# A change to a kernel

A Trainium2 kernel in Tile for eight cores. Each change is traced through the code before it is run; then its result is given, and at the end why.

## The inputs

From the reference program:

~~~python
kernel_name = 'mk_xattn_ffn_d2_seqx_r4_a006cb'
~~~

The reference program's inputs, by name, type and shape, before any split over the cores:

~~~text
x: bfloat16 [4, 512, 512]
ctx_1024: bfloat16 [4, 512, 256]
fside_BxSx2_0: bfloat16 [4, 512, 2]
L0_xattn_Wq: bfloat16 [128, 256]
L0_xattn_bq: bfloat16 [128]
L0_xattn_Wk: bfloat16 [128, 256]
L0_xattn_bk: bfloat16 [128]
L0_ffn_gate_w: bfloat16 [8, 512]
L0_ffn_gate_proj: bfloat16 [8, 352, 512]
L0_ffn_up_proj: bfloat16 [8, 352, 512]
L0_ffn_down_proj: bfloat16 [8, 512, 352]
L1_xattn_Wq: bfloat16 [512, 512]
L1_xattn_Wkv: bfloat16 [256, 1024]
L1_xattn_Wout: bfloat16 [512, 512]
L1_xattn_bout: bfloat16 [512]
L1_ffn_Wg: bfloat16 [1408, 512]
L1_ffn_Wu: bfloat16 [1408, 512]
L1_ffn_Wd: bfloat16 [512, 1408]
L1_ffn_Wr: bfloat16 [8, 512]
L1_ffn_Ag: bfloat16 [8, 16, 512]
L1_ffn_Bg: bfloat16 [8, 1408, 16]
L1_ffn_Au: bfloat16 [8, 16, 512]
L1_ffn_Bu: bfloat16 [8, 1408, 16]
L1_ffn_Ad: bfloat16 [8, 16, 1408]
L1_ffn_Bd: bfloat16 [8, 512, 16]
~~~

## The kernel

This version passes the check below. Parts that the changes do not touch are left out, as marked.

~~~python
import numpy as np
import concourse.bass as bass
from concourse import mybir
BF = mybir.dt.bfloat16
FH = mybir.dt.float16
F32 = mybir.dt.float32
U32 = mybir.dt.uint32
A = mybir.AluOpType
AF = mybir.ActivationFunctionType
X = mybir.AxisListType.X
EPS = 1e-5
CORES = [list(range(8))]
FO = (0, 128, 224)
def input_shard_spec():
    return {
        "x": (("core_a", "core_b"), "hbm", None),
        "ctx_1024": (("core_a", "core_b"), None, None),
        "fside_BxSx2_0": (("core_a", "core_b"), None, None),
    }
def _const_table():
    f = 10000.0 ** (-np.arange(4, dtype=np.float64) / 4)
    fk = np.tile(np.concatenate([f, f]), (128, 1))
    iota8 = np.tile(np.arange(8), (128, 1))
    rows = (np.arange(128) >= 32).astype(np.float32)[:, None]
    return np.concatenate([fk, iota8, rows, np.eye(128)], axis=1).astype(np.float32)
def _slot_table():
    slots = np.tile(np.arange(128) - 1000.0, (128, 1))
    before = np.triu(np.ones((128, 128)), 1)
    return np.concatenate([slots, before], axis=1).astype(np.float16)
def kernel(tc, ins, outs):
    nc = tc.nc
    V, S, G, T, D = nc.vector, nc.scalar, nc.gpsimd, nc.tensor, nc.sync
    from contextlib import ExitStack
    es = ExitStack()
    with es:
        cst = es.enter_context(tc.sbuf_pool(name="cst", bufs=1))
        wrk = es.enter_context(tc.sbuf_pool(name="wrk", bufs=2))
# ... lines 38 to 40 left out
        def ct(shape, dt, name):
            return cst.tile(shape, dt, name=name)
        PB = {"s": 3, "gu": 2, "acc": 1, "aacc": 1, "av": 1}
        def bank(tag, name, shape=None, dt=F32):
            return ps.tile(shape or [128, 512], dt, name=name, tag=tag, bufs=PB[tag])
        RB = {"pe": 6, "rp": 2, "l12": 2, "l3": 2, "l4": 2}
        def r1k(name, tag, dt=FH, shape=None):
            return wrk.tile(shape or [128, 512], dt, name=name, tag=tag, bufs=RB[tag])
        TB = {"lT12": 4, "lT3": 2, "lT4": 4}
        ET = mybir.EngineType
        xt = [ct([128, 512], BF, f"xt{t}") for t in range(2)]
        tab = ct([128, 145], F32, "tab")
        bqk = ct([128, 2], BF, "bqk")
# ... lines 54 to 60 left out
        slots, before = tab2[:, 0:128], tab2[:, 128:256]
# ... lines 62 to 70 left out
        S.dma_start(out=bqk[:, 1:2], in_=ins["L0_xattn_bk"].rearrange("(p o) -> p o", o=1))
        S.dma_start(out=xt[0][:], in_=ins["x"][0, 0:128, :])
        S.dma_start(out=xt[1][:], in_=ins["x"][0, 128:256, :])
        S.dma_start(out=tab[:], in_=tab_d[:, :])
        S.dma_start(out=tab2[:], in_=tab2_d[:, :])
# ... lines 76 to 87 left out
        iota8 = tab[:, 8:16]
        rowm = tab[:, 16:17]
        identF = tab[:, 17:145]
        rw = ct([16, 512], BF, "rw")
        wkv = wrk.tile([128, 2, 1024], BF, name="wkv", tag="wkvo", bufs=1)
# ... lines 93 to 101 left out
        bnat = [
            cst.tile([128, 8, 176], BF, name="bgn"),
            cst.tile([128, 8, 176], BF, name="bun"),
            cst.tile([128, 8, 64], BF, name="bdn"),
        ]
        for c in range(4):
            r = slice(c * 704, (c + 1) * 704)
            q = slice(c * 1024, (c + 1) * 1024)
            gT.append(w0w.tile([128, 4, 704], BF, name=f"gT{c}"))
            uT.append(w0w.tile([128, 4, 704], BF, name=f"uT{c}"))
            d01.append(w0w.tile([128, 2, 1024], BF, name=f"d01_{c}"))
            d2.append(w0w.tile([128, 1, 1024], BF, name=f"d2_{c}"))
# ... lines 114 to 132 left out
        def rope_angles():
            V.tensor_tensor(
                out=ang[:, 1].rearrange("p j (c h) -> p j c h", c=2),
                in0=pos[:].unsqueeze(3).to_broadcast([128, 6, 2, 4]),
                in1=fk[:].unsqueeze(1).to_broadcast([128, 6, 2, 4]),
                op=A.mult,
            )
            V.tensor_scalar_add(ang[:, 0], ang[:, 1], float(np.pi / 2))
            MAGIC = 12582912.0
            V.tensor_scalar(
                out=kk1[:], in0=ang[:], scalar1=float(1 / (2 * np.pi)), scalar2=MAGIC, op0=A.mult, op1=A.add
            )
            V.tensor_scalar(
                out=kk1[:], in0=kk1[:], scalar1=MAGIC, scalar2=float(-2 * np.pi), op0=A.subtract, op1=A.mult
            )
            V.tensor_tensor(out=kk1[:], in0=kk1[:], in1=ang[:], op=A.add)
        def rope_tables():
            S.activation(out=sc[:], in_=kk1[:], func=AF.Sin)
            G.tensor_copy(C16[:], sc[:, 0].unsqueeze(3).to_broadcast([128, 6, 8, 2]))
            G.tensor_scalar(out=nS8[:], in0=sc[:, 1], scalar1=-1.0, scalar2=None, op0=A.mult)
        def ln_sums(src, nm):
            st = wrk.tile([128, 6], F32, name="st_" + nm, tag="st_" + nm, bufs=1)
            V.bn_stats(out=st[:], in_=src)
            return st
        def ln_stats(src, nm, st=None):
            st = st or ln_sums(src, nm)
            mv = wrk.tile([128, 2], F32, name="mv_" + nm, tag="mv_" + nm, bufs=1)
            ve = wrk.tile([128, 1], F32, name="ve_" + nm, tag="ve_" + nm, bufs=1)
            rs = wrk.tile([128, 1], F32, name="rs_" + nm, tag="rs_" + nm, bufs=1)
            V.bn_aggr(out=mv[:], in_=st[:])
            V.tensor_scalar_add(ve[:], mv[:, 1:2], EPS)
            G.tensor_tensor(out=rs[:], in0=ve[:], in1=mhalf[:], op=A.pow)
            return mv, rs
        def ln_apply(src, dst, stats):
            mv, rs = stats
            V.tensor_scalar(out=dst, in0=src, scalar1=mv[:, 0:1], scalar2=rs[:], op0=A.subtract, op1=A.mult)
        def layernorm(src, dst, nm):
            ln_apply(src, dst, ln_stats(src, nm))
        def top2(lg, nm):
            t8 = wrk.tile([128, 8], F32, name="t8" + nm, tag="t8" + nm[0])
            ix = wrk.tile([128, 8], U32, name="ix" + nm, tag="ix" + nm[0])
            ixf = wrk.tile([128, 2], F32, name="ixf" + nm, tag="ixf" + nm[0])
            oh = wrk.tile([128, 2, 8], F32, name="oh" + nm, tag="oh" + nm[0])
            V.max(out=t8[:], in_=lg)
            V.max_index(out=ix[:], in_max=t8[:], in_values=lg)
            V.tensor_copy(ixf[:], ix[:, 0:2])
            for s in range(2):
                V.tensor_scalar(out=oh[:, s, :], in0=iota8, scalar1=ixf[:, s : s + 1], scalar2=None, op0=A.is_equal)
            return t8, oh
        def transposed(src, nm, tag, eng, ltag):
            p = bank(tag, "tp" + nm, [128, 4, 128], FH)
            for k in range(4):
                T.transpose(p[:, k, :], src[:, k * 128 : (k + 1) * 128], identH[:])
            dst = wrk.tile([128, 4, 128], FH, name="lT" + nm, tag=ltag, bufs=TB[ltag])
            if eng is S:
                S.copy(dst[:], p[:])
            else:
                V.tensor_copy(dst[:], p[:])
            return dst
        gates = {}
        def gate_act(pg, F, tanh, key):
            g = gates[key] = wrk.tile([128, 2, 128], FH, name="ga", tag="ga", bufs=6)
            S.activation(
                out=g[:, 0:F], in_=pg[:, 0, 0:F], func=AF.Tanh if tanh else AF.Silu, scale=0.5 if tanh else 1.0
            )
        def gate_mul(pg, F, tanh, key):
            g = gates.pop(key)
            if tanh:
                V.scalar_tensor_tensor(
                    out=g[:, 0:F], in0=g[:, 0:F], scalar=1.0, in1=pg[:, 0, 0:F], op0=A.add, op1=A.mult
                )
            return g
        xr = [ct([128, 512], F32, f"xr{t}") for t in range(2)]
        l2T = []
        TANH = {(1, 0): False, (1, 1): False}
        CAP = 128
        marks, keys, tws = [], [], []
        selT = ct([128, 2, 8, 128], FH, "selT")
        flag0 = ct([1, 1], U32, "flag0")
        def select(kh, t, e4):
            es_ = slice(4 * e4, 4 * e4 + 4)
            V.tensor_tensor(
                out=selb[:, 0, t, es_],
                in0=slots.unsqueeze(1).to_broadcast([128, 4, 128]),
                in1=kh[:, es_].unsqueeze(2).to_broadcast([128, 4, 128]),
                op=A.is_equal,
            )
        def route0(t):
            p = bank("gu", "rt", [128, 8])
            for k in range(4):
                T.matmul(p[:], lhsT=l2T[t][:, k, :], rhs=rwT[:, k, 0:8], start=k == 0, stop=k == 3)
            yield
            lg = wrk.tile([128, 8], F32, name="lg", tag="lg")
            V.tensor_copy(lg[:], p[:])
            t8, oh = top2(lg[:], f"r{t}")
            m = wrk.tile([128, 8], FH, name="m", tag="m")
            marks.append(m)
            V.tensor_tensor(out=m[:], in0=oh[:, 0, :], in1=oh[:, 1, :], op=A.add)
            yield
            p = bank("gu", "sl", [128, 8])
            T.matmul(p[:], lhsT=before, rhs=m[:], start=True, stop=t == 0)
            if t:
                T.matmul(p[:], lhsT=one[:].to_broadcast([128, 128]), rhs=marks[0][:], start=False, stop=True)
                pc = bank("gu", "cn", [1, 8])
                for i in range(2):
                    T.matmul(pc[:], lhsT=one[:], rhs=marks[i][:], start=i == 0, stop=i == 1)
            yield
            kf = wrk.tile([128, 8], F32, name="kf", tag="kf")
            kh = wrk.tile([128, 8], FH, name="kh", tag="kh")
            keys.append(kf)
            V.scalar_tensor_tensor(out=kh[:], in0=m[:], scalar=-1000.0, in1=p[:], op0=A.mult, op1=A.add)
            select(kh, t, 0)
            yield
            select(kh, t, 1)
            if t:
                cmax = wrk.tile([1, 1], F32, name="cmax", tag="cmax")
                V.tensor_reduce(out=cmax[:], in_=pc[:], axis=X, op=A.max)
                V.tensor_scalar(out=flag0[:], in0=cmax[:], scalar1=float(CAP), scalar2=None, op0=A.is_gt)
            yield
            V.tensor_copy(kf[:], kh[:])
            w2 = wrk.tile([128, 2], F32, name="w2", tag="w2")
            ee = wrk.tile([128, 1], F32, name="ee", tag="ee")
            V.tensor_tensor(out=ee[:], in0=t8[:, 0:1], in1=t8[:, 1:2], op=A.subtract)
            S.activation(out=ee[:], in_=ee[:], func=AF.Tanh, scale=0.5)
            yield
            for k, sg in ((0, 0.5), (1, -0.5)):
                V.tensor_scalar(out=w2[:, k : k + 1], in0=ee[:], scalar1=sg, scalar2=0.5, op0=A.mult, op1=A.add)
            tw = wrk.tile([128, 8], F32, name="tw", tag="tw")
            twh = wrk.tile([128, 8], FH, name="twh", tag="twh")
            tws.append(tw)
            V.tensor_scalar(out=tw[:], in0=oh[:, 0, :], scalar1=w2[:, 0:1], scalar2=None, op0=A.mult)
            V.scalar_tensor_tensor(out=tw[:], in0=oh[:, 1, :], scalar=w2[:, 1:2], in1=tw[:], op0=A.mult, op1=A.add)
            V.tensor_copy(twh[:], tw[:])
            G.tensor_tensor(
                out=selb[:, 1, t],
                in0=selb[:, 0, t],
                in1=twh[:].unsqueeze(2).to_broadcast([128, 8, 128]),
                op=A.mult,
            )
            yield
        def slots_T(t):
            p = bank("gu", "selp", [128, 8, 128], FH)
            for e in range(8):
                T.transpose(p[:, e, :], selb[:, 1, t, e, :], identH[:])
            (S.copy if t else V.tensor_copy)(selT[:, t], p[:])
        def dispatch(e4):
            for d in range(4):
                p = bank("s" if d < 3 else "gu", "xg")
                for t in range(2):
                    T.matmul(
                        p[:],
                        lhsT=l2[t][:, d * 128 : (d + 1) * 128],
                        rhs=selb[:, 0, t, 4 * e4 : 4 * e4 + 4, :].rearrange("p e s -> p (e s)"),
                        start=t == 0,
                        stop=t == 1,
                    )
                (S.copy if d % 2 else V.tensor_copy)(
                    xg[:, 4 * e4 : 4 * e4 + 4, d, :], p[:].rearrange("p (e s) -> p e s", e=4)
                )
                yield
        def overflow():
            f = nc.values_load(flag0[0:1, 0:1], engines=(ET.PE, ET.DVE, ET.Activation))
            with tc.If(f > 0):
                for e in range(8):
                    sl = r1k("osl", "pe", FH, [128, 2, 2, 128])
                    for t in range(2):
                        k2 = wrk.tile([128, 1], F32, name="k2", tag="k2")
                        V.tensor_scalar_add(k2[:], keys[t][:, e : e + 1], -float(CAP))
                        V.tensor_scalar(out=sl[:, 0, t], in0=slots, scalar1=k2[:], scalar2=None, op0=A.is_equal)
                        V.tensor_scalar(
                            out=sl[:, 1, t], in0=sl[:, 0, t], scalar1=tws[t][:, e : e + 1], scalar2=None, op0=A.mult
                        )
                    p = bank("s", "ox", [128, 4, 128])
                    for d in range(4):
                        for t in range(2):
                            T.matmul(
                                p[:, d, :],
                                lhsT=l2[t][:, d * 128 : (d + 1) * 128],
                                rhs=sl[:, 0, t],
                                start=t == 0,
                                stop=t == 1,
                            )
                    xe = r1k("oxe", "pe", FH, [128, 4, 128])
                    V.tensor_copy(xe[:], p[:])
                    p = bank("s", "oT", [128, 2, 128], FH)
                    for t in range(2):
                        T.transpose(p[:, t, :], sl[:, 1, t], identH[:])
                    slT = r1k("oslT", "pe", FH, [128, 2, 128])
                    V.tensor_copy(slT[:], p[:])
                    y = bank("gu", "oy")
                    for c in range(3):
                        f0 = (e % 2) * 352 + FO[c]
                        pg = bank("s", "ogu", [128, 2, 128])
                        for gi, w in ((0, gT), (1, uT)):
                            for d in range(4):
                                T.matmul(
                                    pg[:, gi, :],
                                    lhsT=w[e // 2][:, d, f0 : f0 + 128],
                                    rhs=xe[:, d, :],
                                    start=d == 0,
                                    stop=d == 3,
                                )
                        g = wrk.tile([128, 2, 128], FH, name="ga", tag="ga", bufs=6)
                        S.activation(out=g[:, 0], in_=pg[:, 0], func=AF.Silu)
                        h = wrk.tile([128, 2, 128], BF, name="hw", tag="hw", bufs=4)
                        V.scalar_tensor_tensor(
                            out=h[:, 0], in0=pg[:, 1], scalar=rowm if c == 2 else 1.0, in1=g[:, 0], op0=A.mult, op1=A.mult
                        )
                        T.matmul(y[:], lhsT=h[:, 0], rhs=down_w(e, c), start=c == 0, stop=c == 2)
                    ye = r1k("oye", "pe", BF)
                    V.tensor_copy(ye[:], y[:])
                    for t in range(2):
                        y = bank("gu", "oo")
                        T.matmul(y[:], lhsT=slT[:, t], rhs=ye[:], start=True, stop=True)
                        V.tensor_tensor(out=xr[t][:], in0=y[:], in1=xr[t][:], op=A.add)
        Kx = ct([128, 8, 512], FH, "Kx")
        Vx = ct([128, 4, 32, 17], BF, "Vx")
        Qz = []
        krx = [ct([128, 32, 32], FH, f"krx{j}") for j in range(2)]
        qrx = [ct([128, 32, 32], FH, f"qrx{t}") for t in range(2)]
        def rope_steps(p, j, dst):
            ra = r1k("ra", "rp")
            rb = r1k("rb", "rp")
            V.tensor_tensor(
                out=ra[:].rearrange("p (h d) -> p h d", h=32),
                in0=p[:].rearrange("p (h d) -> p h d", h=32),
                in1=C16[:, j].rearrange("p a b -> p (a b)").unsqueeze(1).to_broadcast([128, 32, 16]),
                op=A.mult,
            )
            yield
            pv = p[:].rearrange("p (h d two) -> p h d two", h=32, two=2)
            rv = rb[:].rearrange("p (h d two) -> p h d two", h=32, two=2)
            for o, s in ((0, nS8[:, j]), (1, S8[:, j])):
                V.tensor_tensor(
                    out=rv[:, :, :, o], in0=pv[:, :, :, 1 - o], in1=s.unsqueeze(1).to_broadcast([128, 32, 8]), op=A.mult
                )
            yield
            V.tensor_tensor(
                out=dst[:, :, 0:16],
                in0=ra[:].rearrange("p (h d) -> p h d", h=32),
                in1=rb[:].rearrange("p (h d) -> p h d", h=32),
                op=A.add,
            )
            yield
        LIMIT = 200.0
        kn = ct([128, 4, 32], BF, "kn")
        knm = ct([128, 1], BF, "knm")
        kmax = ct([1, 1], F32, "kmax")
        def norms(src, dst, square=True):
            if square:
                sq = r1k("sq", "rp", BF, [128, 32, 16])
                G.tensor_tensor(out=sq[:], in0=src[:, :, 0:16], in1=src[:, :, 0:16], op=A.mult)
            else:
                sq = src
            for w in (8, 4, 2):
                G.tensor_tensor(out=sq[:, :, 0:w], in0=sq[:, :, 0:w], in1=sq[:, :, w : 2 * w], op=A.add)
            G.tensor_tensor(out=dst, in0=sq[:, :, 0], in1=sq[:, :, 1], op=A.add)
        def top_norm(col, out, tag):
            p = bank(tag, "tn", [1, 128])
            T.matmul(p[:], lhsT=col, rhs=identB[:], start=True, stop=True)
            V.tensor_reduce(out=out, in_=p[:], axis=X, op=A.max)
        unsafe = {}
        def check(t, qs, tag):
            qn = wrk.tile([128, 1], BF, name="qn", tag="qn")
            qmax = wrk.tile([1, 1], F32, name="qmax", tag="qmax")
            V.tensor_reduce(out=qn[:], in_=qs[:], axis=X, op=A.max)
            yield
            top_norm(qn[:], qmax[:], tag)
            flag = unsafe[t] = wrk.tile([1, 1], U32, name="flag", tag="flag")
            V.tensor_scalar(
                out=flag[:], in0=qmax[:], scalar1=kmax[:], scalar2=LIMIT * LIMIT, op0=A.mult, op1=A.is_ge
            )
        def place_queries(t, tag, split=False):
# ... lines 406 to 411 left out
            for gh in range(2):
                for i in range(4):
                    r = slice(32 * i, 32 * i + 32)
                    gs = slice(gh * 4, gh * 4 + 4)
                    if split and gh:
                        S.copy(Qz[t][r, gs, i, :], ps_[gh][r])
                    else:
                        V.tensor_copy(Qz[t][r, gs, i, :], ps_[gh][r])
                    if not split and i % 2:
                        yield
        def shift_queries(t, tag):
            f = nc.values_load(unsafe[t][0:1, 0:1], engines=(ET.PE, ET.DVE))
            with tc.If(f > 0):
                for g in range(8):
                    for i in range(4):
# ... lines 427 to 429 left out
                        mx = wrk.tile([128, 1], F32, name="mx", tag="mx", bufs=4)
# ... lines 431 to 434 left out
                for _ in place_queries(t, tag):
                    pass
        def clear_keys():
            G.memset(Vx[:, :, :, 16:17], 1.0)
            for j in range(2):
                G.memset(krx[j][:, :, 17:32], 0.0)
                G.memset(krx[j][:, :, 16:17], 256.0)
        def clear_queries(t):
            Qz.append(wrk.tile([128, 8, 4, 128], FH, name=f"Qz{t}", tag=f"qz{t}", bufs=1))
            for g in range(8):
                tc.keep_in_program_order(G.memset(Qz[t][:, g], 0.0))
        def vals(j, tag="av"):
            p = bank(tag, "vv")
            for c in range(2):
                T.matmul(
                    p[:],
                    lhsT=ctxT[:, c, j * 128 : (j + 1) * 128],
                    rhs=wkv[:, c, 512:1024],
                    start=c == 0,
                    stop=c == 1,
                )
            S.copy(Vx[:, j, :, 0:16], p[:].rearrange("p (h d) -> p h d", h=32))
        kps = {}
        def keys_mm(j):
            p = kps[j] = bank("av" if j else "aacc", "kk")
            for c in range(2):
                T.matmul(
                    p[:],
                    lhsT=ctxT[:, c, j * 128 : (j + 1) * 128],
                    rhs=wkv[:, c, 0:512],
                    start=c == 0,
                    stop=c == 1,
                )
        def keys_t(j):
            p = bank("av" if j else "aacc", "kxp", [128, 8, 128], FH)
            for g in range(8):
                T.transpose(
                    p[:, g, :], krx[j % 2][:, 4 * g : 4 * g + 4, :].rearrange("p h u -> p (h u)"), identH[:]
                )
            S.copy(Kx[:, :, j * 128 : (j + 1) * 128], p[:])
# ... lines 475 to 478 left out
        NA = (11, 11, 4)
        def sort(n_):
            if True:
                src, na = bnat[n_], NA[n_]
                srts[n_] = wrk.tile([128, 11, 128], BF, name="srt", tag="srt", bufs=2)
                tc.keep_in_program_order(
                    G.tensor_copy(
                        srts[n_][:, 0:na, :].rearrange("p a (e r) -> p a e r", e=8),
                        src[:].rearrange("p e (a r) -> p a e r", a=na),
                    )
                )
# ... lines 490 to 505 left out
        for e in range(0, 8, 2):
            GROUPS0 += [[(e, 0), (e, 1)], [(e + 1, 0), (e + 1, 1)], [(e, 2), (e + 1, 2)]]
        def down_w(e, c):
            q, o = e // 2, (e % 2) * 512
            return d01[q][:, c, o : o + 512] if c < 2 else d2[q][:, 0, o : o + 512]
        ct0 = []
        def ffn0():
            N = len(GROUPS0)
            pgs, hws, ys, yes, outb = {}, {}, {}, {}, []
            for k in range(N + 4):
                if k < N:
                    pg = pgs[k] = bank("s", "gu0", [128, 2, 2, 128])
                    for gi, w in ((0, gT), (1, uT)):
                        for fi, (e, c) in enumerate(GROUPS0[k]):
                            f0 = (e % 2) * 352 + FO[c]
                            for d in range(4):
                                T.matmul(
                                    pg[:, gi, fi, :],
                                    lhsT=w[e // 2][:, d, f0 : f0 + 128],
                                    rhs=xg[:, e, d, :],
                                    start=d == 0,
                                    stop=d == 3,
                                )
                        if gi == 1:
                            gate_act(pg, 2, False, ("f0", k))
                        yield
                if 1 <= k <= N:
                    i = k - 1
                    sg = gate_mul(pgs[i], 2, False, ("f0", i))
                    hws[i] = wrk.tile([128, 2, 128], BF, name="hw", tag="hw", bufs=4)
                    V.scalar_tensor_tensor(
                        out=hws[i][:],
                        in0=pgs[i][:, 1],
                        scalar=rowm if GROUPS0[i][0][1] == 2 else 1.0,
                        in1=sg[:],
                        op0=A.mult,
                        op1=A.mult,
                    )
                if 3 <= k < N + 3:
                    i = k - 3
                    for fi, (e, c) in enumerate(GROUPS0[i]):
                        if c == 0:
                            ys[e] = bank("gu", "yo")
                        T.matmul(ys[e][:], lhsT=hws[i][:, fi, :], rhs=down_w(e, c), start=c == 0, stop=c == 2)
                        if c == 2:
                            yes[e] = wrk.tile([128, 512], BF, name="ye", tag="ye", bufs=3)
                            (S.copy if e % 2 else V.tensor_copy)(yes[e][:], ys[e][:])
                if k >= 4 and GROUPS0[k - 4][0][1] == 2:
                    if not outb:
                        outb += [bank("acc", "out0"), bank("aacc", "out1")]
                    for t in range(2):
                        for e, _ in GROUPS0[k - 4]:
                            T.matmul(
                                outb[t][:], lhsT=selT[:, t, e, :], rhs=yes[e][:], start=e == 0, stop=e == 7
                            )
                yield
            V.tensor_tensor(out=xr[0][:], in0=outb[0][:], in1=xr[0][:], op=A.add)
            ct0.append(ln_stats(xr[0][:], "c0"))
            V.tensor_tensor(out=xr[1][:], in0=outb[1][:], in1=xr[1][:], op=A.add)
        ans = {}
        def att_prep(t, prep):
            l3 = r1k(f"l3_{t}", "l3")
            if t:
                st = ln_stats(xr[t][:], f"c{t}")
                for _ in range(6):
                    yield
            else:
                st = ct0[0]
                keep_warm(4, "acc")
                yield
                yield
            ln_apply(xr[t][:], l3[:], st)
            if t == 0:
                V.tensor_reduce(out=knm[:], in_=kn[:].rearrange("p j h -> p (j h)"), axis=X, op=A.max)
# ... lines 580 to 585 left out
            if t == 0:
                top_norm(knm[:], kmax[:], "av")
                keep_warm(2, "acc")
            l3T = wrk.tile([128, 4, 128], FH, name=f"lTc{t}", tag="lT3", bufs=2)
            V.tensor_copy(l3T[:], p[:])
# ... lines 591 to 596 left out
            if t == 0:
                keep_warm(6, "acc")
            yield
            yield
            rope = rope_steps(p, 4 + t, qrx[t])
            next(rope)
            yield
            next(rope)
            qs = wrk.tile([128, 32], BF, name="qs", tag="qs")
            if t == 0:
                sq = r1k("sq", "pe", BF, [128, 32, 16])
                S.activation(out=sq[:], in_=p[:].rearrange("p (h d) -> p h d", h=32), func=AF.Square)
                norms(sq, qs[:], square=False)
# ... lines 610 to 622 left out
        def att_units():
            pes, avs = {}, {}
            def values(n):
                t, u = n // 32, n % 32
                g, j = u // 4, u % 4
                if u == 0:
                    ans[t] = r1k(f"an{t}", "l3")
                anv = ans[t][:].rearrange("p (h d) -> p h d", h=32)
                if u % 16 == 0:
                    avs[g // 4] = bank("av", f"av{t}", [128, 16, 17])
                av, pe = avs[g // 4], pes.pop(n)
                for i in range(4):
                    h = 4 * g + i
                    T.matmul(
                        av[:, h % 16, :],
                        lhsT=pe[:, i * 128 : (i + 1) * 128],
                        rhs=Vx[:, j, h, :],
                        start=(h % 16 == 0 and j == 0),
# ... lines 641 to 643 left out
                if u % 16 == 15:
                    gh = u // 16
                    rd = wrk.tile([128, 16], F32, name="rd", tag="rd")
                    V.reciprocal(out=rd[:], in_=av[:, :, 16])
                    V.tensor_tensor(
                        out=anv[:, gh * 16 : gh * 16 + 16, :],
                        in0=av[:, :, 0:16],
                        in1=rd[:].unsqueeze(2).to_broadcast([128, 16, 16]),
                        op=A.mult,
                    )
            for n in range(64):
# ... lines 655 to 663 left out
                )
                pes[n] = r1k("pe", "pe", BF)
                S.activation(out=pes[n][:], in_=p[:], func=AF.Exp, scale=0.25)
                if n >= 2:
# ... lines 668 to 672 left out
        def att_end(t, tag):
# ... lines 674 to 679 left out
            anT = wrk.tile([128, 4, 128], FH, name=f"lTn{t}", tag="lT3", bufs=2)
            (S.copy if t else V.tensor_copy)(anT[:], p[:])
            yield
            p = bank(tag, "po")
# ... lines 684 to 691 left out
        def ffn1_prep(t, prep):
            l4 = r1k(f"l4_{t}", "l4")
            st = ln_stats(xr[t][:], f"d{t}")
            for _ in range(5):
                yield
            ln_apply(xr[t][:], l4[:], st)
            yield
            p = bank(prep, f"tpd{t}", [128, 4, 128], FH)
# ... lines 700 to 702 left out
            l4T = l4Ts[t] = wrk.tile([128, 4, 128], FH, name=f"lTd{t}", tag="lT4", bufs=4)
            (S.copy if t else V.tensor_copy)(l4T[:], p[:])
            yield
        def ffn1_route(t, prep):
            l4T = l4Ts[t]
            p = bank(prep, "rt1", [128, 8])
            for k in range(4):
                T.matmul(p[:], lhsT=l4T[:, k, :], rhs=rwT[:, k, 8:16], start=k == 0, stop=k == 3)
            yield
            lg = wrk.tile([128, 8], F32, name="lg1", tag="lg1")
            V.tensor_copy(lg[:], p[:])
            nm = wrk.tile([128, 1], F32, name="nm", tag="nm")
            ex = wrk.tile([128, 8], F32, name="ex", tag="ex")
            sx = wrk.tile([128, 1], F32, name="sx", tag="sx")
            pr = wrk.tile([128, 2], F32, name="pr", tag="pr")
            mk = wrk.tile([128, 4, 8], FH, name="mk", tag="mk")
            t8, oh = top2(lg[:], f"s{t}")
            V.tensor_scalar_mul(nm[:], t8[:, 0:1], -1.0 if TANH[1, t] else -0.5)
            V.tensor_copy(mk[:, 0, :], oh[:, 0, :])
            V.tensor_tensor(out=mk[:, 1, :], in0=oh[:, 1, :], in1=oh[:, 0, :], op=A.subtract)
            yield
            yield
            yield
            mx16 = r1k("mx16", "l4", shape=[128, 4, 8, 16])
            V.tensor_copy(mx16[:, 0:2], mk[:, 0:2].unsqueeze(3).to_broadcast([128, 2, 8, 16]))
            yield
# ... lines 729 to 733 left out
            mT = mTs[t] = wrk.tile([128, 4, 128], FH, name="mT", tag="lT4", bufs=4)
            V.tensor_copy(mT[:, 0:2], p[:, 0:2])
            xa = xas[t] = wrk.tile([128, 2, 2, 128], FH, name="xa", tag="xa")
            px = bank(prep, "xap", [128, 2, 128]) if prep != "aacc" else bank("acc", "xap", [128, 2, 128])
            for gi, w in ((0, agT), (1, auT)):
                for d in range(4):
# ... lines 740 to 755 left out
            else:
# ... lines 757 to 759 left out
                e2 = wrk.tile([128, 8], F32, name="e2", tag="e2")
# ... lines 761 to 781 left out
        def ffn1(t, tags, ob, acct, aacct, lag, ntanh):
            l4T = l4Ts[t]
            N = len(GROUPS1)
            gus, hbs, hss = {}, {}, {}
            accs = []
            def open_acc():
                accs.append(bank(acct, f"acc1_{t}"))
                accs.append(bank(aacct, f"aacc{t}", [128, 2, 128]))
            def base(g):
                fs = GROUPS1[g]
                pg = gus[g] = bank(tags[g % len(tags)], "gu1", [128, 2, 2, 128])
                first = True
                for gi, w in ((0, WgT), (1, WuT)):
                    for fi, f in enumerate(fs):
                        for d in range(4):
                            T.matmul(
                                pg[:, gi, fi, :],
                                lhsT=w[:, d, f * 128 : (f + 1) * 128],
                                rhs=l4T[:, d, :],
# ... lines 801 to 805 left out
                hbs[g] = wrk.tile([128, 2, 128], BF, name="hb", tag="hb", bufs=6)
                hss[g] = wrk.tile([128, 2, 2, 128], BF, name="hs", tag="hs", bufs=6)
                gate_act(pg, len(fs), g < ntanh, ("f1", t, g, 0))
            def lora(g, s):
                xa = xas[t]
# ... lines 811 to 821 left out
            def mul(g, k):
                F = len(GROUPS1[g])
                tanh = k == 0 and g < ntanh
                a = gate_mul(gus[g], F, tanh, ("f1", t, g, k))
                dst = hbs[g][:, 0:F] if k == 0 else hss[g][:, 0:F, k - 1, :]
                V.scalar_tensor_tensor(
                    out=dst,
                    in0=a[:, 0:F],
                    scalar=2.0 if ntanh and not tanh else 1.0,
                    in1=gus[g][:, 1, 0:F],
                    op0=A.mult,
# ... lines 833 to 855 left out
            if lag == 1:
                for g in range(N + 2):
# ... lines 858 to 873 left out
                    yield
            else:
                for g in range(N + 5):
                    if ok(g):
# ... lines 878 to 892 left out
                    yield
            acc, aacc = accs
            dm = wrk.tile([128, 2, 128], BF, name="dm", tag="dm")
            V.tensor_tensor(out=dm[:], in0=aacc[:], in1=mTs[t][:, 2:4, :], op=A.mult)
            yield
            for s in range(2):
                T.matmul(acc[:], lhsT=dm[:, s, :], rhs=bdT[:], start=False, stop=s == 1, skip_group_check=True)
            yield
            w = 512 // len(ob)
            for i, o in enumerate(ob):
                cs = slice(i * w, i * w + w)
                V.scalar_tensor_tensor(
                    out=o[:], in0=acc[:, cs], scalar=0.5 if ntanh else 1.0, in1=xr[t][:, cs], op0=A.mult, op1=A.add
                )
        wz = ct([128, 128], BF, "wz")
        def keep_warm(n, tag):
            p = bank(tag, "wz")
            for _ in range(n):
                T.matmul(
                    p[:].rearrange("p (a b) -> p a b", a=4),
                    lhsT=wz[:],
                    rhs=wz[:].unsqueeze(1).to_broadcast([128, 4, 128]),
                    start=True,
                    stop=True,
                )
        def warmer(ns, tag):
            for n in ns:
                if n:
                    keep_warm(n, tag)
                yield
        def run(*gens, until=None, steps=10**6, unit=10**6):
            live = [[g, n, 0] for g, n in gens]
            for _ in range(steps):
                if not live or done[0] >= unit:
                    return
                k = min(live, key=lambda v: (v[2] + 1) / v[1])
                try:
                    next(k[0])
                    k[2] += 1
                except StopIteration:
# ... lines 933 to 935 left out
        def chain(*gs):
            for g in gs:
                yield from g
        WgT = WuT = agT = auT = WdT = adT = every = wout = None
        def late_out():
            nonlocal wout
            wout = wrk.tile([128, 4, 512], BF, name="wout", tag="wkvo", bufs=1)
            D.dma_start(out=wout[:], in_=ins["L1_xattn_Wout"].rearrange("(k p) n -> p k n", p=128))
        def late_weights():
# ... lines 945 to 947 left out
            WgT = late.tile([128, 4, 1408], BF, name="WgT")
            WuT = late.tile([128, 4, 1408], BF, name="WuT")
            agT = late.tile([128, 4, 128], BF, name="agT")
            auT = late.tile([128, 4, 128], BF, name="auT")
            WdT = late.tile([128, 11, 512], BF, name="WdT")
            adT = late.tile([128, 11, 128], BF, name="adT")
            every = [
                [late.tile([128, 8, 512 // n], BF, name=f"every{t}{i}") for i in range(n)] for t, n in enumerate((1, 2))
# ... lines 956 to 962 left out
        def gather(t):
            n = len(ob[t])
            with tc.collective(replica_groups=CORES, shared_outs=[e[:] for e in every[t]], sems=n) as cc:
                for e, o, sem in zip(every[t], ob[t], cc.sems):
                    cc.remote_dma_broadcast_einops(e[:], o[:], remote_sem=sem, repeat="R p f -> S p R f")
                for e, sem in zip(every[t], cc.sems):
                    cc.wait_inc(sem, 16, acquire=[e[:]])
            with tc.If(nc.sync.partition_id() == 0):
                rows = outs[0].rearrange("b (h t p) (n d) -> t n p (b h) d", h=2, t=2, n=n)
                for i, e in enumerate(every[t]):
                    D.dma_start(out=rows[t, i], in_=e[:])
        ob = [[ct([128, 512 // n], BF, f"ob{t}{i}") for i in range(n)] for t, n in enumerate((1, 2))]
        l1T = []
        attT = ct([128, 4, 512], FH, "attT")
        rwT = ct([128, 4, 16], BF, "rwT")
        bqkf = ct([128, 2], F32, "bqkf")
        qT = ct([128, 512], FH, "qT")
        kT = ct([128, 512], FH, "kT")
        with tc.manual_schedule(engines={ET.PE, ET.Activation, ET.DVE}):
            clear_keys()
            V.memset(wz[:], 0.0)
            keep_warm(8, "av")
            V.tensor_copy(bqkf[:], bqk[:])
            sa = [ln_stats(xt[0][:], "a0")]
            l1 = [r1k(f"l1_{t}", "l12") for t in range(2)]
            for w, b, dst in ((wk0, 1, kT), (wq0, 0, qT)):
                p = bank("gu", "qk")
                for c in range(2):
                    T.matmul(p[:], lhsT=w[:, c, :], rhs=ctxT[:, c, :], start=c == 0, stop=c == 1)
                if b == 0:
                    for cs in (slice(0, 128), slice(128, 512)):
                        V.tensor_scalar(out=dst[:, cs], in0=p[:, cs], scalar1=bqkf[:, 0:1], scalar2=None, op0=A.add)
                else:
                    S.activation(out=dst[:], in_=p[:], func=AF.Identity, bias=bqkf[:, 1:2], scale=1.0)
            V.tensor_copy(identH[:], identF)
            ln_apply(xt[0][:], l1[0][:], sa[0])
            V.tensor_copy(identB[:], identF)
            P0, dg, sums, mxs = [], [], [], []
            def energy(i, tag="s"):
                p = bank(tag, "en")
                T.matmul(p[:], lhsT=qT[:, i * 128 : (i + 1) * 128], rhs=kT[:], start=True, stop=True)
                mx = wrk.tile([128, 1], F32, name="mx", tag="mx", bufs=4)
                V.tensor_reduce(out=mx[:], in_=p[:], axis=X, op=A.max, negate=True)
                P0.append(r1k(f"P0_{i}", "pe"))
                sums.append(wrk.tile([128, 1], F32, name="ss", tag="ss", bufs=4))
                S.activation(out=P0[i][:], in_=p[:], func=AF.Exp, bias=mx[:], scale=1.0, accum_out=sums[i][:])
            def diag(i):
                V.reciprocal(out=sums[i][:], in_=sums[i][:])
                dg.append(ct([128, 128], FH, f"dg{i}"))
                V.tensor_scalar(out=dg[i][:], in0=identH[:], scalar1=sums[i][:], scalar2=None, op0=A.mult)
            keep_warm(3, "aacc")
            energy(0)
            energy(1)
            energy(2)
            st1 = ln_sums(xt[1][:], "a1")
            energy(3, "av")
            l1T.append(transposed(l1[0], "a0", "gu", S, "lT12"))
            keys_mm(0)
            diag(0)
            sa.append(ln_stats(xt[1][:], "a1", st1))
            vals(0, "acc")
            diag(1)
            pr_ = bank("gu", "rwp", [128, 4, 16], BF)
            for k in range(4):
                T.transpose(pr_[:, k, :], rw[:, k * 128 : (k + 1) * 128], identB[0:16, 0:16])
            diag(2)
            ln_apply(xt[1][:], l1[1][:], sa[1])
            diag(3)
            for j in range(4):
                if j == 1:
                    V.tensor_copy(rwT[:], pr_[:])
                p = bank("s", "at")
                for i in range(4):
                    T.matmul(
                        p[:, i * 128 : (i + 1) * 128],
                        lhsT=P0[i][:, j * 128 : (j + 1) * 128],
                        rhs=dg[i][:],
                        start=True,
                        stop=True,
                    )
                if j == 0:
                    S.copy(attT[:, j, :], p[:])
                elif j == 2:
                    S.copy(attT[:, j, :], p[:])
                else:
                    V.tensor_copy(attT[:, j, :], p[:])
            l1T.append(transposed(l1[1], "a1", "gu", S, "lT12"))
            keep_warm(2, "av")
            xm = []
            for t in range(2):
                xm.append(bank("acc" if t == 0 else "gu", "xm"))
                for j in range(4):
                    T.matmul(xm[t][:], lhsT=l1T[t][:, j, :], rhs=attT[:, j, :], start=j == 0, stop=j == 3)
            S.activation(out=warm[:], in_=mhalf[:], func=AF.Silu)
            vals(1, "s")
            vals(2, "s")
            l2 = [r1k(f"l2_{t}", "l12") for t in range(2)]
            V.tensor_tensor(out=xr[0][:], in0=xm[0][:], in1=xt[0][:], op=A.add)
            sb0 = ln_stats(xr[0][:], "b0")
            V.tensor_tensor(out=xr[1][:], in0=xm[1][:], in1=xt[1][:], op=A.add)
            ln_apply(xr[0][:], l2[0][:], sb0)
            l2T.append(transposed(l2[0], "b0", "gu", S, "lT12"))
            selb = wrk.tile([128, 2, 2, 8, 128], FH, name="selb", tag="qz0", bufs=1)
            xg = wrk.tile([128, 8, 4, 128], FH, name="xg", tag="qz1", bufs=1)
            r0, r1 = route0(0), route0(1)
            next(r0)
            sb1 = ln_stats(xr[1][:], "b1")
            vals(3, "s")
            keys_mm(1)
            keep_warm(2, "s")
            next(r0)
            ln_apply(xr[1][:], l2[1][:], sb1)
            next(r0)
            l2T.append(transposed(l2[1], "b1", "gu", S, "lT12"))
            next(r1)
            keep_warm(5, "s")
            next(r0)
            next(r1)
            next(r1)
            next(r1)
            g0 = dispatch(0)
            next(g0)
            next(g0)
            next(r0)
            next(g0)
            next(r1)
            for _ in g0:
                pass
            rope_angles()
            rope_tables()
            for _ in range(2):
                for r in (r0, r1):
                    next(r, None)
            overflow()
            for _ in dispatch(1):
                pass
            for t in range(2):
                G.memset(qrx[t][:, :, 16:32], 0.0)
            f0 = ffn0()
            for _ in range(4):
                next(f0)
            slots_T(0)
            slots_T(1)
            clear_queries(0)
            def rest():
                for j in range(4):
                    yield from rope_steps(kps[j], j, krx[j % 2])
                    norms(krx[j % 2], kn[:, j])
                    yield
                    yield
                    keys_t(j)
                    yield
                    yield
                    if 1 <= j < 3:
                        keys_mm(j + 1)
                        yield
            rk = rest()
            run((f0, 36), (rk, 34), until=rk)
            late_out()
            sort(0)
            sort(1)
            for _ in f0:
                pass
            clear_queries(1)
            late_weights()
            S.activation(out=warm[:], in_=mhalf[:], func=AF.Exp)
            p0, lb = att_prep(0, "s"), lora_b()
            run((p0, 25), (lb, 16), until=p0)
            shift_queries(0, "s")
            ua = att_units()
            p1 = att_prep(1, "gu")
            run((ua, 20), (p1, 26), (lb, 20), until=p1)
            run((ua, 2), (lb, 2), unit=22)
            shift_queries(1, "gu")
            run((ua, 2), (lb, 2), unit=34)
            for _ in lb:
                pass
            e0 = chain(att_end(0, "gu"), ffn1_prep(0, "aacc"))
            run((ua, 14), (e0, 15), until=e0)
            r0 = ffn1_route(0, "aacc")
            f10 = ffn1(0, ["gu", "gu", "s", "s", "s"], ob[0], "acc", "aacc", 2, 2)
            run((ua, 16), (r0, 16), (f10, 6), until=ua)
            for _ in r0:
                pass
            e1 = chain(att_end(1, "av"), ffn1_prep(1, "av"))
            run((e1, 17), (f10, 12), (warmer((0, 1, 1), "acc"), 17), until=e1)
            f11 = ffn1(1, ["gu", "s", "s", "s", "gu", "gu"], ob[1], "acc", "aacc", 2, 0)
            r1 = ffn1_route(1, "av")
            run((r1, 20), (f10, 14), steps=12)
            run((r1, 12), (f10, 9), (f11, 7), until=f10)
            gather(0)
            run((r1, 10), (f11, 9), until=r1)
            for _ in f11:
                pass
        gather(1)
~~~

## The check

Each version is built for the chip and then run in the instruction-level simulator with its race detector on. The run must end, and the outputs must be finite and agree with the reference within bounds. A version can fail by a data race, a semaphore race, a deadlock, NaN or inf, wrong values, a read of memory that it has not written, or a refusal by the build. The simulator fills memory that was never written with NaN and refuses most reads of bytes that still belong to an earlier tile. Tile gives a tile its slot at its first write; tiles of one tag take their slots in the order in which the code first writes them, while other ready work may be reordered; a deadlock over slots is found when the kernel is built.

## Change 1, to the kernel above

~~~diff
--- before.py
+++ after.py
@@ -277,7 +277,7 @@
             (S.copy if t else V.tensor_copy)(selT[:, t], p[:])
         def dispatch(e4):
             for d in range(4):
-                p = bank("s" if d < 3 else "gu", "xg")
+                p = bank("gu" if e4 or d == 3 else "s", "xg")
                 for t in range(2):
                     T.matmul(
                         p[:],
@@ -302,7 +302,7 @@
                         V.tensor_scalar(
                             out=sl[:, 1, t], in0=sl[:, 0, t], scalar1=tws[t][:, e : e + 1], scalar2=None, op0=A.mult
                         )
-                    p = bank("s", "ox", [128, 4, 128])
+                    p = bank("gu", "ox", [128, 4, 128])
                     for d in range(4):
                         for t in range(2):
                             T.matmul(
@@ -314,15 +314,15 @@
                             )
                     xe = r1k("oxe", "pe", FH, [128, 4, 128])
                     V.tensor_copy(xe[:], p[:])
-                    p = bank("s", "oT", [128, 2, 128], FH)
+                    p = bank("gu", "oT", [128, 2, 128], FH)
                     for t in range(2):
                         T.transpose(p[:, t, :], sl[:, 1, t], identH[:])
                     slT = r1k("oslT", "pe", FH, [128, 2, 128])
                     V.tensor_copy(slT[:], p[:])
-                    y = bank("gu", "oy")
+                    y = bank("acc", "oy")
                     for c in range(3):
                         f0 = (e % 2) * 352 + FO[c]
-                        pg = bank("s", "ogu", [128, 2, 128])
+                        pg = bank("gu", "ogu", [128, 2, 128])
                         for gi, w in ((0, gT), (1, uT)):
                             for d in range(4):
                                 T.matmul(
@@ -332,13 +332,12 @@
                                     start=d == 0,
                                     stop=d == 3,
                                 )
-                        g = wrk.tile([128, 2, 128], FH, name="ga", tag="ga", bufs=6)
+                        g = r1k("og", "pe", BF, [128, 2, 128])
                         S.activation(out=g[:, 0], in_=pg[:, 0], func=AF.Silu)
-                        h = wrk.tile([128, 2, 128], BF, name="hw", tag="hw", bufs=4)
                         V.scalar_tensor_tensor(
-                            out=h[:, 0], in0=pg[:, 1], scalar=rowm if c == 2 else 1.0, in1=g[:, 0], op0=A.mult, op1=A.mult
+                            out=g[:, 1], in0=pg[:, 1], scalar=rowm if c == 2 else 1.0, in1=g[:, 0], op0=A.mult, op1=A.mult
                         )
-                        T.matmul(y[:], lhsT=h[:, 0], rhs=down_w(e, c), start=c == 0, stop=c == 2)
+                        T.matmul(y[:], lhsT=g[:, 1], rhs=down_w(e, c), start=c == 0, stop=c == 2)
                     ye = r1k("oye", "pe", BF)
                     V.tensor_copy(ye[:], y[:])
                     for t in range(2):
@@ -1014,23 +1013,23 @@
             energy(0)
             energy(1)
             energy(2)
-            st1 = ln_sums(xt[1][:], "a1")
             energy(3, "av")
             l1T.append(transposed(l1[0], "a0", "gu", S, "lT12"))
             keys_mm(0)
             diag(0)
-            sa.append(ln_stats(xt[1][:], "a1", st1))
+            st1 = ln_sums(xt[1][:], "a1")
             vals(0, "acc")
             diag(1)
             pr_ = bank("gu", "rwp", [128, 4, 16], BF)
             for k in range(4):
                 T.transpose(pr_[:, k, :], rw[:, k * 128 : (k + 1) * 128], identB[0:16, 0:16])
             diag(2)
-            ln_apply(xt[1][:], l1[1][:], sa[1])
             diag(3)
+            sa.append(ln_stats(xt[1][:], "a1", st1))
+            V.tensor_copy(rwT[:], pr_[:])
             for j in range(4):
                 if j == 1:
-                    V.tensor_copy(rwT[:], pr_[:])
+                    ln_apply(xt[1][:], l1[1][:], sa[1])
                 p = bank("s", "at")
                 for i in range(4):
                     T.matmul(
@@ -1047,7 +1046,6 @@
                 else:
                     V.tensor_copy(attT[:, j, :], p[:])
             l1T.append(transposed(l1[1], "a1", "gu", S, "lT12"))
-            keep_warm(2, "av")
             xm = []
             for t in range(2):
                 xm.append(bank("acc" if t == 0 else "gu", "xm"))
@@ -1088,20 +1086,27 @@
             next(r1)
             for _ in g0:
                 pass
+            f0, g1 = ffn0(), dispatch(1)
+            next(f0)
+            next(f0)
+            for i in range(4):
+                next(g1)
+                next(f0)
             rope_angles()
             rope_tables()
             for _ in range(2):
                 for r in (r0, r1):
                     next(r, None)
+            next(f0)
+            next(f0)
             overflow()
-            for _ in dispatch(1):
-                pass
             for t in range(2):
                 G.memset(qrx[t][:, :, 16:32], 0.0)
-            f0 = ffn0()
-            for _ in range(4):
-                next(f0)
+            next(f0)
+            next(f0)
             slots_T(0)
+            next(f0)
+            next(f0)
             slots_T(1)
             clear_queries(0)
             def rest():
~~~

### Trace

1. The diff, hunk by hunk.
- `dispatch`: bank tag becomes `"gu"` for all d when `e4` is 1. For `e4` 0 it stays s, s, s, gu.
- `overflow`: `ox`, `oT` and `ogu` go from s to gu, and `oy` goes from gu to acc. Tiles `ga` and `hw` are replaced by one `og` tile of tag pe, BF, [128,2,128].
- Prologue: `ln_sums` and `ln_stats` of `a1` move later. The `rwT` copy moves before the j loop, and `ln_apply` of `l1[1]` moves to j == 1. `keep_warm(2, "av")` goes.
- Main order: `ffn0` starts before `overflow`. `dispatch(1)` is interleaved with it, and f0 takes 12 steps before `clear_queries(0)` instead of 4.

2. `dispatch(1)` data. It reads `selb[:, 0, t, 4:8]`, written by `select(kh, t, 1)` in step 5 of each route generator. Calls of r0 before `for _ in g0` number five (three early, one after `keep_warm(5, "s")`, one between g0 steps), and r1 also has five. Both selects are therefore traced before g1. The four `next(g1)` calls trace d = 0 to 3, each up to its yield, and nothing follows the fourth yield. All of `xg[:, 4:8]` is written.

3. `dispatch(1)` banks. Tag gu has 2 slots. Earlier gu tiles are `sl` of t=1, read in r1 step 4, and `cn`, read by the `cmax` reduce in r1 step 5. The `xg` tile of g0 d=3 is read by its S.copy. All reads precede g1, and each g1 bank is evacuated right after its matmuls. Two slots suffice.

4. ffn0's steps. For k < 12 there are three yields: after gi=0, after gi=1, and at the end. Before `overflow` there are 2 + 4 + 2 = 8 steps: k=0 and k=1 whole, and both gi halves of k=2. Groups 0 to 2 use only experts 0 and 1, whose `xg[:, e]` came from `dispatch(0)`. No read precedes its write.

5. Does the If find a slot held by ffn0? At step 8 pgs[0] has been consumed (the k=1 tail, step 6), while pgs[1] and pgs[2] hold two s slots. The If takes no s bank now. ffn0 opens gu only at k=3 (`ys`), which is step 12, so gu is empty. acc last held `xm[0]`, read by the `xr[0]` add, and `outb` opens at k=6. So acc is free as well.

6. Inside the If, gu goes `ox` (freed by the `xe` copy), `oT` (freed by the `slT` copy), three `ogu` (each freed by the Silu and the multiply), then two `oo`. At most two are needed at once. `oy` accumulates c=0..2 in acc, apart from the `ogu` banks, so their start flags cannot clear its written bits. The Trainium skill's PSUM page gives that clearing as the whole bank in the quadrants written.

7. The pe tag, 6 slots, per expert: `osl`, `oxe`, `oslT`, three `og`, `oye`, that is 7. `oye` is the seventh and takes `osl`'s slot; `osl`'s last reader is the `oT` transpose, earlier on PE. The next `osl` finds `oxe`'s slot free, since `oxe` is read last by the c=2 gate/up matmuls. Slots come free in time. P0_0 to P0_3 were read by the `at` matmuls long before. `og` is 512 bytes per partition against a 1024-byte slot, so SBUF does not grow.

8. Operands of `og`: ScalarE writes `g[:, 0]`, VectorE writes `g[:, 1]` from PSUM and SBUF, and the matmul takes BF `g[:, 1]` with BF `down_w`. Only one VectorE tensor input is in PSUM. Both halves are written before use.

9. Overflow's inputs: `keys[t]` is filled in route step 6 and `tws[t]` in step 7. The two-trip loop over (r0, r1) runs steps 6 and 7 and still precedes `overflow()`. `flag0` was written in r1 step 5. Its `xr` adds come before ffn0's final adds, both on VectorE.

10. After the If: step 9 multiplies group 1 and frees pgs[1]; step 10 opens pgs[3]. `slots_T(0)` takes gu and is copied out. Steps 11 and 12 finish k=3 and open `ys[0]` in gu. `slots_T(1)` takes the other slot and is copied by S. `ys[1]` opens at k=4 after that copy. `ys[0]` and `ys[1]` close at k=5, `ys[2]` opens at k=6. `selT` is first read at k=6, after both copies. `selb` is last read by `slots_T(1)`, traced before `clear_queries(0)` reuses qz0.

11. The sharpest question: aacc has one slot. `kps[0]` holds it, `keys_t(0)` needs it next, and ffn0 takes it for `out1` until its very end. If `out1` came first in order, `keys_t(0)` on PE would wait for later PE matmuls. `outb` opens in the k=6 tail, f0 step 21, which is the 9th step inside `run` now (17th before). `keys_t(0)` falls in rk step 6, after three rope yields and two more.

12. `run` picks the smaller of (c+1)/36 and (c+1)/34. rk step 6 has 6/34 = 0.176; f0 step 7 has 0.194 and step 9 has 0.25. `keys_t(0)` is traced before `outb`, and its S.copy frees the bank. Later `keys_mm` and `keys_t` use av. The order closes the cycle.

13. f0 has 40 yields, 28 left; rk has 4·7 + 2 = 30. f0 now ends before rk inside `run`. Its tail then adds `outb` to `xr` and appends `ct0`, and the later `for _ in f0` is empty. The StopIteration lines of `run` are left out; the printed `live` list and `until` show no dependence on f0 outliving rk. rk uses neither s nor gu.

14. Prologue. `st1` is written by `ln_sums` before `ln_stats(..., st1)`, and `sa[1]` exists before j == 1. `l1[1]` is written at j == 1, before `transposed(l1[1], ...)` and after `l1[0]`, so l12 order holds. `rwT` reads `pr_` after its four transposes, which precede the `at` matmuls on PE. The removed warm-up wrote only scratch in av; `keys_mm(1)` still waits for `energy(3, "av")`'s readers through the slot.

15. `hw` (4) and `ga` (6) are now used by ffn0 alone at this point, with at most three hw and two or three ga live. `clear_queries(1)` reuses `xg`'s slot after f0 is exhausted.

16. Forecast: no fault found. The riskiest new access is ffn0's earlier claim on aacc against `keys_t(0)`; the ratio 6/34 before 9/36 closes it. Remaining doubt lies in bank and gate tiles held open across the If and in `run`'s unseen lines.

Verdict before the run: it passes the check (chance of passing: 86 in 100).

### Result

The version passed the check.

## Why change 1 passed

A near version deadlocked:

~~~text
concourse.bass_interp.DeadlockException: Deadlock detected!
Tile Qz0_1279 (needed by I-1280, InstMemset from kernel.py::445) is waiting for a slot of tag 'qz0' of pool 'wrk' (bufs=1); all of that tag's slots are held by selb_401.
Tile ga_658 (needed by I-622, BassTileConditionalBlock from kernel.py::295) is waiting for a slot of tag 'ga' (without tag= or offset=, a tile's tag is its name) of pool 'wrk' (bufs=6); only 2 of that tag's slots are held (by ga_556, ga_615), but this control-flow block can't start until as many are free as its body uses.
[cut]
~~~

From that version to this one:

~~~diff
--- before.py
+++ after.py
@@ -333,11 +333,10 @@
                                     stop=d == 3,
                                 )
-                        g = wrk.tile([128, 2, 128], FH, name="ga", tag="ga", bufs=6)
+                        g = r1k("og", "pe", BF, [128, 2, 128])
                         S.activation(out=g[:, 0], in_=pg[:, 0], func=AF.Silu)
-                        h = wrk.tile([128, 2, 128], BF, name="hw", tag="hw", bufs=4)
                         V.scalar_tensor_tensor(
-                            out=h[:, 0], in0=pg[:, 1], scalar=rowm if c == 2 else 1.0, in1=g[:, 0], op0=A.mult, op1=A.mult
+                            out=g[:, 1], in0=pg[:, 1], scalar=rowm if c == 2 else 1.0, in1=g[:, 0], op0=A.mult, op1=A.mult
                         )
-                        T.matmul(y[:], lhsT=h[:, 0], rhs=down_w(e, c), start=c == 0, stop=c == 2)
+                        T.matmul(y[:], lhsT=g[:, 1], rhs=down_w(e, c), start=c == 0, stop=c == 2)
                     ye = r1k("oye", "pe", BF)
                     V.tensor_copy(ye[:], y[:])
~~~

The easiest place to break was `tc.If(f > 0)` in `overflow()`, now entered with `ffn0` already open. The message states the rule: the control-flow block "can't start until as many are free as its body uses". It is not enough that slots would rotate inside the body.

After eight `next(f0)` calls, `gate_act` has written gate tiles for k=0, 1 and 2, and only the first has been consumed by `gate_mul`. Two are held, matching the near run's `ga_556` and `ga_615`. That run's body asked for `ga` with `bufs=6`, so four free slots were too few. The multiplies that free the two are traced after the If, and VectorE is under `manual_schedule`, so they likely waited behind the block. `Qz0_1279` waiting on `selb_401` is likely downstream, since `slots_T` also follows the If.

`g = r1k("og", "pe", BF, [128, 2, 128])` moves the body to tag `pe`, whose only earlier tiles, `P0_0` to `P0_3`, were last read by the `at` matmuls. All six slots are free. Dropping the body's `hw` tile also matters: `hws[0]` is held there, leaving three of four. The cut message does not show that tag.

The same rule favours the moved banks: `pgs[1]` and `pgs[2]` hold two of three `s` slots, while `gu` and `acc` are empty.

On a chip. No chip run of this version is shown, and a pass in the simulator leaves that open.

The trace in hindsight. The forecast was right, but the deciding rule is missing. Step 5 came nearest: it counted two `s` slots held and found `gu` and `acc` empty at the If. Step 7 closed `pe` by rotation inside the body and by the `P0` readers; the latter is what leaves all six slots free at the start. Step 15 counted live `ga` and `hw` tiles without comparing them with what the block would need, so the reason for the `og` edit went unstated. The result settles step 16's doubt about tiles held across the If, and step 13's about `run`, whose StopIteration lines are left out.

To carry over. When work is moved ahead of a `tc.If` under a manual schedule, count, for every tag of which the body first writes tiles, the slots still held at entry: the block needs all the slots that those tiles use free before it starts.
